# A change to a kernel

A Trainium2 kernel in Tile. Each change is traced through the code before it is run; then its result is given, and at the end why.

## The kernel

This version passes the check below. Parts that the changes do not touch are left out, as marked.

~~~python
from contextlib import ExitStack, nullcontext
import concourse.bass as bass
import concourse.tile as tile
from concourse import bass_isa, mybir
from concourse._compat import with_exitstack
from concourse.masks import make_identity
F32 = mybir.dt.float32
F32R = mybir.dt.float32r
BF16 = mybir.dt.bfloat16
U8 = mybir.dt.uint8
AF = mybir.ActivationFunctionType
ALU = mybir.AluOpType
AX = mybir.AxisListType
PSUM = bass.MemoryType.PSUM
P = 128
BN_EPS = 1e-6
LN_EPS = 1e-5
NEG_BIG = -9000000000000000.0
TINY = 1e-30
(G_ENC, B_ENC, MB_ENC, MG_ENC, MBETA_ENC, MB_DEC, MG_DEC, MBETA_DEC, Q_B, K_B) = range(10)
NPRM = 10
@with_exitstack
# ... lines 23 to 47 left out
):
    nc = tc.nc
    N, F = x.shape
    H = w0.shape[1]
    C = F // P
    NT = (N + P - 1) // P
    NFULL = N // P
    BLOCKS = [(i * P, min(P, N - i * P)) for i in range(NT)]
    BANK = 512
    Q = 32
    REST = N - NFULL * P
    assert 0 < REST <= Q and C * Q == P
    const = ctx.enter_context(tc.tile_pool(name="const", bufs=1))
    big = ctx.enter_context(tc.tile_pool(name="big", bufs=1))
    small = ctx.enter_context(tc.tile_pool(name="small", bufs=4))
    ident = const.tile([P, P], F32, name="ident")
    make_identity(nc, ident)
    prm_sb = const.tile([P, NPRM, C], F32, name="prm_sb")
    rdeg = const.tile([P, NT], F32, name="rdeg")
    ones = const.tile([P, P], F32, name="ones")
    nc.vector.memset(ones, 1.0)
    quarters = const.tile([P, C, Q], F32, name="quarters")
# ... lines 70 to 78 left out
    def rows_tile(name):
        return big.tile([P, NT, F], F32, tag="rows", name=name)
    def load_weight(pool, w, name):
        t = pool.tile([P, C, F], F32, tag=name, name=name)
        nc.sync.dma_start(t, w.rearrange("(c p) o -> p c o", p=P))
        return t
    def load_row(pool, v, name):
        t = pool.tile([P, F], F32, tag=name, name=name)
        nc.sync.dma_start(t, v.partition_broadcast(P))
        return t
    def inv_std(dst, var, eps):
        nc.vector.tensor_scalar(dst, var, eps, None, ALU.add)
        nc.scalar.activation(dst, dst, AF.Sqrt)
        nc.vector.reciprocal(dst, dst)
    def row_stats(y, n):
        st = small.tile([P, 6], F32, tag="ln_st", name="ln_st")
        nc.vector.bn_stats(st[:n], y)
        mv = small.tile([P, 2], F32, tag="ln_mv", name="ln_mv")
        nc.vector.bn_aggr(mv[:n], st[:n])
        rstd = small.tile([P, 1], F32, tag="ln_rstd", name="ln_rstd")
        inv_std(rstd[:n], mv[:n, 1:2], LN_EPS)
        return mv[:n, 0:1], rstd[:n]
    def layer_norm(dst, y, n):
        mean, rstd = row_stats(y, n)
        nc.vector.tensor_scalar(dst, y, mean, rstd, ALU.subtract, ALU.mult)
    def project_rows(ps, xt, w, n):
        for c in range(C):
            nc.tensor.matmul(ps[:n], xt[:, c, :n], w[:, c, :], start=(c == 0), stop=(c == C - 1))
    NHALF, HB, HP = 2, 3, 2
    HW = 2 * ((N + 3) // 4)
    assert HW <= HB * BANK and NT * P - N < P and NT % 2 == 0
    HSPAN = [(k * HW, min(HW, N - k * HW)) for k in range(NHALF)]
    BW = 2 * ((HW + 2 * HB - 1) // (2 * HB))
    HCH = [[(q * BW, min(BW, w - q * BW)) for q in range(HB)] for _, w in HSPAN]
    CHUNKS = [(h0 + q0, w) for (h0, _), ch in zip(HSPAN, HCH) for q0, w in ch]
    NCH = len(CHUNKS)
    PIECES = [(0, P), (P, CHUNKS[0][1] - P)] + CHUNKS[1:]
    SQ = 4
    SW = 2 * ((HW + 2 * SQ - 1) // (2 * SQ))
    SCH = [[(q * SW, min(SW, w - q * SW)) for q in range(SQ)] for _, w in HSPAN]
    BIG, GUARD = 1.0e30, 1.0 + 2.0**-21
    ORDER = list(range(NT // 2)) + [NT - 1] + list(range(NT // 2, NT - 1))
    ALONE, LAST = 3, 2
    assert ORDER.index(NT - 1) % 2 == ALONE % 2 == NT % 2 + 1
    KEPT = [(8, 11, 14, 18), (1, 4, 7, 9, 11, 14, 17, 20)]
    KEPT = [[ORDER[k] for k in places] for places in KEPT]
    zeros = const.tile([P, NT, NHALF], F32, name="zeros")
    nc.vector.memset(zeros, 0.0)
    dram = ctx.enter_context(tc.tile_pool(name="dram", bufs=1, space=bass.MemoryType.DRAM))
    adj_d = dram.tile([N, N], F32, name="adj_d")
    mqk_d = dram.tile([C, P, C, P], F32, name="mqk_d")
    wqT_d = dram.tile([P, C, P], F32, name="wqT_d")
    wkT_d = dram.tile([P, C, F], F32, name="wkT_d")
    qscale = float(1.0 / F**0.5)
    uq = const.tile([P, C], F32, name="uq")
    feats = ExitStack()
    pf = feats.enter_context(tc.tile_pool(name="feat", bufs=1, side="right"))
    with ExitStack() as l0:
        p0 = l0.enter_context(tc.tile_pool(name="l0", bufs=1))
        kept_d = {
            (hf, p, jt): dram.tile([P, HP, HW], F32, name=f"kept_{hf}_{p}_{jt}")
# ... lines 140 to 144 left out
        f1_d = dram.tile([H, N], F32, name="f1_d")
        SR = SQ * SW // 17
        assert SR <= P and SR * 17 == SQ * SW
        sum_d = dram.tile([H, NHALF, SQ, SW], F32, name="sum_d")
        rs_d = dram.tile([H, NHALF, SQ, SW], F32, name="rs_d")
        def feat_tile(name):
            return pf.tile([P, C, N], F32, tag="feat", name=name)
        ones32 = p0.tile([P, 32], F32, name="ones32")
        nc.vector.memset(ones32, 1.0)
        f2h = p0.tile([P, NT, H], F32, name="f2h")
        nc.vector.memset(f2h[:, NT - 1, :], 0.0)
        HR = (HB - 1) * Q + REST
        def copies(rows):
            for r in range(1, HB):
                nc.gpsimd.dma_start(rows[r * Q : r * Q + REST], rows[:REST])
        bm1 = p0.tile([P, C], F32, name="bm1")
        w0T_sb = p0.tile([P, H, P], F32, name="w0T_sb")
        xw = rows_tile("xw")
        xT_sb = feat_tile("xT_sb")
        def load_mlp(w, name):
            t = pf.tile([P, C, F], F32, tag="mlp_w", name=name)
            nc.sync.dma_start(t, w.rearrange("(c p) o -> p c o", p=P))
            return t
        def project(att, psum):
            held = pf.tile([P, C, F], F32, tag="mlp_w", name="held").rearrange("p c f -> p (c f)")
            w0x = held[:, : H * (P + 2)].rearrange("p (h e) -> p h e", h=H)
            v12 = att.tile([P, H, 2], F32, tag="v12", name="v12", bufs=1)
# ... lines 172 to 175 left out
            for ci, (c0, w) in enumerate(CHUNKS):
# ... lines 177 to 182 left out
                if HB <= ci and len(blocks) < 2:
                    j0 = P * len(blocks)
                    a = att.tile([P, HW], F32, tag="a", name="a", bufs=4)
                    nc.sync.dma_start(a[:, : HSPAN[0][1]], adjT[j0 : j0 + P, : HSPAN[0][1]])
                    blocks.append(a)
            nc.sync.dma_start(prm_sb, prm)
            pv = psum.tile([P, H, 2], F32, tag="psm0", name="pv")
# ... lines 190 to 196 left out
            stage, *f1b = [
                att.tile([P, HW], F32, tag="f1b", name=name, bufs=HP + 1)
                for name in ["f1_rows"] + ["f1b"] * HP
            ]
            def f1_rows(ci, dst):
                c0, w = CHUNKS[ci]
                pf = psum.tile([P, BANK], F32, tag=f"psm{ci % 2}", name="pf")
                for h in range(H):
                    nc.tensor.matmul(
                        pf[32 * h : 32 * h + 32, :w],
                        wv1[:, h, :],
                        xT_sb[:, h, c0 : c0 + w],
                        start=True,
                        stop=True,
                    )
                nc.vector.tensor_copy(dst[:, :w], pf[:, :w])
# ... lines 213 to 220 left out
            def values_of(jt):
                j0, n = BLOCKS[jt]
                pxw = psum.tile([P, H // HP, BANK], F32, tag=f"po{jt % HB}", name="pxw")
# ... lines 224 to 244 left out
            AT_ONCE = NT - 5
            for jt in range(AT_ONCE):
                values_of(jt)
            def rest(step):
                with tc.issue_after(step.ins):
                    for jt in range(AT_ONCE, NT):
                        values_of(jt)
                    for ci in range(HB, NCH):
                        c0, w = CHUNKS[ci]
                        f1c = att.tile([P, BW], F32, tag="rs", name="f1c")
                        f1_rows(ci, f1c)
                        nc.gpsimd.dma_start(f1_d[:, c0 : c0 + w], f1c[0 : 32 * H : 32, :w])
                    copies(xw[:, NT - 1, :])
                    copies(f2h[:, NT - 1, :])
                    nc.vector.tensor_scalar(bm1, prm_sb[:, MB_DEC, :], 1.0, None, ALU.subtract)
            return f1b, blocks, spread, rest
        def spread_sums(att, hf, p):
            w = HSPAN[hf][1]
            t = att.tile([P, HP, HW], F32, tag="rb", name="rb", bufs=1)
            src = rs_d[HP * p : HP * (p + 1), hf]
            even = (SQ - 1) * SW
            for k in range(HP):
# ... lines 267 to 270 left out
                nc.sync.dma_start(
                    t[:, k, even:w],
                    src[k, SQ - 1, SW - (w - even) :].partition_broadcast(P),
                )
            return t
        def attention_pass(values, first, att, psum, finish, f1b=None, blocks=(), spread=None, rest=None, taken={}):
            def count(hf, jt, att, a=None):
                h0, w = HSPAN[hf]
                j0, n = BLOCKS[jt]
                if a is None:
                    a = att.tile([P, HW], F32, tag="a", name="a", bufs=3)
                    nc.sync.dma_start(a[:n, :w], adj_d[j0 : j0 + n, h0 : h0 + w])
                z = att.tile([P, HW], U8, tag="z", name="z", bufs=1)
                nc.vector.tensor_scalar(
                    z[:n, :w],
                    a[:n, :w],
                    -0.5 * BIG,
                    None,
                    ALU.is_lt,
                    ALU.add,
                    accum_out=zeros[:n, jt, hf : hf + 1],
                )
            def form(hf, p, jt, att, prepare, f1b, tv):
                h0, w = HSPAN[hf]
                j0, n = BLOCKS[jt]
                src = adjT if prepare else adj_d
                if prepare and hf == 0 and jt < len(blocks):
                    a = blocks[jt]
                else:
                    a = att.tile([P, HW], F32, tag="a", name="a", bufs=4 if first else 3)
                    early = prepare and hf == 0 and jt < len(blocks) + 2
                    with tc.issue_after(spread.ins) if early else nullcontext():
                        loads.append(
                            nc.sync.dma_start(a[:n, :w], src[j0 : j0 + n, h0 : h0 + w])
                        )
                if n < P:
                    for r in range(HB):
                        if r > 0:
                            nc.sync.dma_start(
                                a[r * Q : r * Q + n, :w], src[j0 : j0 + n, h0 : h0 + w]
                            )
                        if r + 1 < HB:
                            nc.sync.dma_start(
                                a[r * Q + n : (r + 1) * Q, :w], src[: Q - n, h0 : h0 + w]
                            )
                    n = HR
                if prepare:
                    z = att.tile([P, HW], F32, tag="z", name="z", bufs=1)
                    nc.vector.tensor_scalar(z[:n, :w], a[:n, :w], 0.0, None, ALU.is_equal)
                    nc.vector.scalar_tensor_tensor(
                        a[:n, :w], z[:n, :w], -BIG, a[:n, :w], ALU.mult, ALU.add
                    )
                    m = BLOCKS[jt][1]
                    nc.gpsimd.dma_start(adj_d[j0 : j0 + m, h0 : h0 + w], a[:m, :w])
                turn = opening.get(jt) if prepare and hf == 0 else None
                for k in range(HP):
                    h = HP * p + k
                    with tc.issue_after(turn.ins) if turn else nullcontext():
                        tanh = nc.scalar.activation(
                            tv[:, k, :],
                            f1b[k][:n, :w],
                            AF.Tanh,
                            bias=f2h[:n, jt, h : h + 1],
                            scale=0.5,
                        )
                ab = a[:n, :w].unsqueeze(1).to_broadcast([n, HP, w])
                step = nc.vector.scalar_tensor_tensor(tv, tv, GUARD, ab, ALU.add, ALU.mult)
                exp = nc.scalar.activation(tv, tv, AF.Exp, scale=0.5)
                if not opening:
                    opening[1] = tanh
                if len(opening) < 4:
                    opening[len(opening) + 1] = exp
                if not first and p == (jt in KEPT[0]):
                    with tc.issue_after(step.ins):
                        count(hf, jt, att, a)
                return step
            def sum_tiles():
                return [
                    psum.tile([P, BANK], F32, tag=f"psm{k}", name="psm", bufs=1) for k in range(HP)
                ]
# ... lines 351 to 354 left out
            for hf, (h0, w) in enumerate(HSPAN):
                for p in range(H // HP):
                    prepare = first and p == 0
                    if f1b is None or not prepare or hf > 0:
# ... lines 359 to 362 left out
                        if first:
                            f1b = [
                                att.tile([P, HW], F32, tag="f1b", name="f1b", bufs=HP + 1)
# ... lines 366 to 370 left out
                        else:
                            both = att.tile([P, HP, HW], F32, tag="f1b", name="f1b", bufs=2)
# ... lines 373 to 377 left out
                    if first and rest is None:
                        sums = sum_tiles()
                    before = None
                    for place, jt in enumerate(ORDER):
                        n = BLOCKS[jt][1]
                        if place > (3 if first else 0) and later:
                            later.pop(0)()
                        t = att.tile([P, HP, HW], F32, tag="t", name="t", bufs=4)
                        tv = t[:n, :, :w]
                        kept = kept_d.get((hf, p, jt))
                        if kept is None or first:
                            rows = n if n == P else HR
                            with ExitStack() as order:
                                for ins in taken.values() if place == 2 else ():
                                    order.enter_context(tc.issue_after(ins.ins))
                                step = form(hf, p, jt, att, prepare, f1b, t[:rows, :, :w])
                            if rest is not None:
                                rest(step)
                                rest = None
                                sums = sum_tiles()
                            if kept is not None:
                                nc.gpsimd.dma_start(kept[:n, :, :w], tv)
                        else:
                            for r in range(0, P if n == P else HB * Q, P if n == P else Q):
                                nc.sync.dma_start(t[r : r + n, :, :w], kept[:n, :, :w])
                            if p == 0 and jt in KEPT[1]:
                                count(hf, jt, att)
                        if po is None:
                            both = [
                                psum.tile([P, HP, BANK], F32, tag=f"po{q}", name="po", bufs=1)
                                for q in range(HB)
                            ]
                            po = [both[q][:, k, :] for k in range(HP) for q in range(HB)]
                        for k in range(HP):
                            h = HP * p + k
                            for q, (q0, qw) in enumerate(HCH[hf]):
                                r = 0 if n == P else q * Q
                                nc.tensor.matmul(
                                    po[HB * k + q][:, :qw],
                                    values[r : r + n, jt, h * P : (h + 1) * P],
                                    t[r : r + n, k, q0 : q0 + qw],
# ... lines 419 to 421 left out
                        if not first:
                            continue
                        if prepare or not ALONE <= place < NT - LAST:
                            whole, m = [t[:, k, :] for k in range(HP)], n
                        elif n < P:
                            m = P
                            for k in range(HP):
                                nc.vector.tensor_tensor(
                                    whole[k][:n, :w], whole[k][:n, :w], tv[:, k, :], ALU.add
                                )
                        elif before is None:
                            before = t
                            continue
                        else:
                            whole, m = [], P
                            for k, tag in enumerate(("z", "pair")):
                                both = att.tile([P, HW], F32, tag=tag, name="pair", bufs=1)
# ... lines 439 to 457 left out
        def elu(pool, ps, w, bias=None, less=-1.0, dst=None, last=False):
            r = pool.tile([P, BW], F32, tag="elu_r", name="elu_r", bufs=4)[:, :w]
            m = pool.tile([P, BW], F32, tag="elu_m", name="elu_m", bufs=2)[:, :w]
# ... lines 461 to 464 left out
            if last:
                ready = small.tile([P, 1], F32, tag="ready", name="ready")
# ... lines 467 to 471 left out
        def stats_tile(name, k):
            return p0.tile([P, C, k, 6], F32, tag=name, name=name)
        def batch_scale(stats, gamma, name, more=0):
            mv = pf.tile([P, C, 2], F32, name=f"{name}_mv")
            for c in range(C):
                k = stats.shape[2] - (more if c + 1 < C else 0)
                nc.vector.bn_aggr(mv[:, c, :], stats[:, c, :k].rearrange("p k s -> p (k s)"))
            scale = pf.tile([P, C], F32, name=f"{name}_scale")
            inv_std(scale, mv[:, :, 1], BN_EPS)
            nc.vector.tensor_tensor(scale, scale, prm_sb[:, gamma, :], ALU.mult)
            return scale, mv[:, :, 0]
        ready = [None]
        def batch_shift(scale, mean, beta, name):
            shift = pf.tile([P, C], F32, name=f"{name}_shift")
            nc.vector.tensor_tensor(shift, mean, scale, ALU.mult)
            ready[0] = nc.vector.tensor_tensor(shift, prm_sb[:, beta, :], shift, ALU.subtract)
            return shift
# ... lines 489 to 504 left out
        bias = p0.tile([P, 2, C], F32, name="enc_bias")
        with (
            tc.tile_pool(name="att_a", bufs=2) as att,
            tc.tile_pool(name="ps_a", bufs=1, space=PSUM) as psum,
        ):
# ... lines 510 to 513 left out
            def keep(hf, p, po, sums):
# ... lines 515 to 524 left out
                sm = [att.tile([P, BW], F32, tag="rs", name="sm") for _ in range(HP)]
                if not final:
# ... lines 527 to 533 left out
                    few = att.tile([SR, HP, 17], F32, tag="few", name="few", bufs=1)
# ... lines 535 to 540 left out
                    def scaled(k, r, counted):
                        h = HP * p + k
                        q0, qw = SCH[hf][r]
                        dst = ft[:, h, h0 + q0 : h0 + q0 + qw]
                        if not counted:
                            nc.vector.tensor_tensor(dst, dst, rb[:, k, q0 : q0 + qw], ALU.mult)
                        else:
                            nc.vector.bn_stats(stats[:, h, SQ * hf + r, :], dst)
                    return [
                        lambda k=k, r=r, counted=counted: scaled(k, r, counted)
                        for k in range(HP)
                        for r in range(SQ)
                        for counted in (False, True)
                    ]
                sel = att.tile([P, HW], F32, tag="a", name="sel", bufs=4)
                for r in range(SQ):
                    nc.vector.tensor_copy(
                        sel[:, r * P : (r + 1) * P],
                        ident[:, 32 * r : 32 * r + 1].to_broadcast([P, P]),
                    )
                for k in range(HP):
# ... lines 562 to 565 left out
                    for r, (q0, qw) in enumerate(SCH[hf]):
                        pb = psum.tile(
# ... lines 568 to 587 left out
            for name, w in (("wq", wq), ("wk", wk)):
                for part in range(2):
                    tag = "z" if len(raws) == 3 else "a"
                    t = att.tile([P, HW], F32, tag=tag, name=name, bufs=1 if tag == "z" else 4)
# ... lines 592 to 599 left out
            for k, wt in enumerate((wqT, wkT)):
                for o in range(C):
                    slot = o % 2
                    tp = psum.tile([P, BANK], F32, tag=f"psm{slot}", name="tp_w", bufs=1)
# ... lines 604 to 611 left out
        with (
            tc.tile_pool(name="att_c", bufs=1) as att,
            tc.tile_pool(name="ps_c", bufs=1, space=PSUM) as psum,
        ):
            mqk = emb[:, NT - 3 * C : NT - 2 * C, :]
            def merged(c):
                ps = psum.tile([P, F], F32, tag="misc", name="ps_m", bufs=2)
                for o in range(C):
                    nc.tensor.matmul(
                        ps,
                        wqT[:, o, c * P : (c + 1) * P],
                        wkT[:, o, :],
                        start=(o == 0),
                        stop=(o == C - 1),
                    )
                nc.scalar.activation(mqk[:, c, :], ps, AF.Copy, scale=qscale)
# ... lines 628 to 630 left out
            pm = small_product(
                psum.tile([P, F], F32, tag="misc", name="ps_shift", bufs=2),
# ... lines 633 to 656 left out
            pu = small_product(
                psum.tile([P, F], F32, tag="misc", name="ps_u", bufs=2),
# ... lines 659 to 664 left out
            for ci, (c0, w) in enumerate(CHUNKS):
                pss = []
                for o in range(C):
                    if o % HP == 0:
                        slot = (C * ci + o) // HP % HB
                        pair = psum.tile([P, HP, BANK], F32, tag=f"po{slot}", name="ps_mlp")
# ... lines 671 to 689 left out
                while turned < NT and sum(BLOCKS[turned]) <= c0 + w:
                    j0, n = BLOCKS[turned]
                    tp = psum.tile([P, C, P], F32, tag="misc", name="tp_emb", bufs=2)
# ... lines 693 to 726 left out
            def load_x(x_held, ci):
                c0, w = PIECES[ci]
                nc.sync.dma_start(
                    x_held[ci], xT[:, c0 : c0 + w].rearrange("(c p) j -> p c j", p=P)
                )
            def decode(hf, p, po, rb):
                h0, w = HSPAN[hf]
                if p == 0:
                    linked = att.tile([P, HW], BF16, tag="linked", name="linked")
# ... lines 736 to 743 left out
                def take(k, q):
                    h = HP * p + k
                    q0, qw = HCH[hf][q]
                    nc.vector.scalar_tensor_tensor(
                        t[:, h, q0 : q0 + qw],
                        po[HB * k + q][:, :qw],
                        scale2[:, h : h + 1],
                        rb[:, k, q0 : q0 + qw],
                        ALU.mult,
                        ALU.mult,
                    )
                def shifted(k, q):
                    h = HP * p + k
                    q0, qw = HCH[hf][q]
                    y = t[:, h, q0 : q0 + qw]
                    nc.vector.scalar_tensor_tensor(
                        y, y, shift2[:, h : h + 1], linked[:, q0 : q0 + qw], ALU.add, ALU.mult
                    )
                def turn(k, q):
                    h = HP * p + k
                    q0, qw = HCH[hf][q]
                    y = t[:, h, q0 : q0 + qw]
                    ps = po[HB * k + q]
                    if not final:
                        ps = psum.tile([P, BANK], F32, tag="misc", name="ps_y", bufs=2)
                    nc.tensor.matmul(ps[:, :qw], w0T_sb[:, h, :], y, start=True, stop=True)
                    elu(att, ps[:, :qw], qw, dst=y)
                def mlp(q, o, st, wide, part=None):
# ... lines 772 to 776 left out
                    ps = psum.tile([P, BANK], F32, tag="misc", name="ps_dec", bufs=2)
# ... lines 778 to 786 left out
                    if wide:
                        if o == 0:
                            st["r"] = att.tile([P, HP, HW], F32, tag="t", name="r_dec", bufs=4)
# ... lines 790 to 801 left out
                    def add(dst, y, r, o, nth):
                        nc.vector.tensor_tensor(dst, y, r, ALU.add)
                        nc.vector.bn_stats(stats[:, o, nth, :], dst)
# ... lines 805 to 816 left out
                def after(k, q):
                    shifted(k, q)
                    turn(k, q)
# ... lines 820 to 832 left out
                def begin(q):
                    for k in range(HP):
                        take(k, q)
                    for k in range(HP):
                        shifted(k, q)
                def turns(q):
                    for k in range(HP):
                        turn(k, q)
# ... lines 841 to 863 left out
                rest = [
                    att.tile([P, HP, HW], F32, tag="t", name=name, bufs=4).rearrange(
# ... lines 866 to 872 left out
                w1_sb = pf.tile([P, C, F], F32, tag="mlp_w", name="w1_sb")
# ... lines 874 to 893 left out
        dsum = small.tile([P, NT], F32, tag="dsum", name="dsum")
# ... lines 895 to 900 left out
    with (
        tc.tile_pool(name="l1", bufs=1) as p1,
        tc.tile_pool(name="l1ps", bufs=2, space=PSUM) as psum,
        ExitStack() as main,
    ):
        hid_hi = p1.tile([P, NT, F], F32R, name="hid_hi")
        hid_lo = p1.tile([P, NT, F], F32R, name="hid_lo")
        nc.gpsimd.memset(hid_hi[:, NT - 1, :].bitcast(F32), 0.0)
        work = main.enter_context(tc.tile_pool(name="l1w", bufs=2))
        with tc.tile_pool(name="l1a", bufs=1) as pre:
# ... lines 911 to 914 left out
            for ci, (c0, w) in enumerate(PIECES):
# ... lines 916 to 925 left out
                while turned < NT and sum(BLOCKS[turned]) <= c0 + w:
                    it = turned
                    i0, n = BLOCKS[it]
                    tp = psum.tile([P, C, P], F32, tag="po0", name="tp_out")
                    for c in range(C):
                        nc.tensor.transpose(tp[:n, c, :], ot[:, c, i0 : i0 + n], ident)
                    ps = psum.tile([P, F], F32, tag="po1", name="ps_hid")
# ... lines 933 to 935 left out
                    less = small.tile([P, 1], F32, tag="less", name="less")
                    nc.vector.tensor_scalar(less[:n], mean, rstd, -1.0, ALU.mult, ALU.mult)
                    nc.scalar.activation(xs[:n, it, :], rows, AF.Identity, bias=less[:n], scale=rstd)
                    full = pre.tile([P, F], F32, tag="full", name="full")
# ... lines 940 to 953 left out
        pw2 = l2_weights.enter_context(tc.tile_pool(name="l2wt", bufs=1, side="right"))
        G = 4
        later = []
        for g in range(0, NT, G):
# ... lines 958 to 965 left out
            pos = {
                it: psum.tile([P, F], F32, tag=f"po{it - g}", name="ps_nb", bufs=1 + (it - g < 2))
                for it in group
            }
            for jt, (j0, m) in enumerate(BLOCKS):
# ... lines 971 to 973 left out
                raw = work.tile([P, G * P], F32, tag="raw", name="raw", bufs=5)
                a = work.tile([P, G * P], F32R, tag="at", name="at", bufs=3)
# ... lines 976 to 1003 left out
    featp = ctx.enter_context(tc.tile_pool(name="featp", bufs=1))
    GROUP = 3
    lonely = NT % GROUP == 1
    GROUPS = [list(range(g, min(g + GROUP, NT))) for g in range(0, NT - lonely, GROUP)]
    if lonely:
        GROUPS[-1].append(NT - 1)
    GSPAN = [(g[0] * P, sum(BLOCKS[it][1] for it in g)) for g in GROUPS]
    GW = max(w for _, w in GSPAN)
    GB = max(len(g) for g in GROUPS)
    def key_tile(name):
        t = featp.tile([P, C, NFULL * P + Q], F32, tag="keys", name=name)
        nc.vector.memset(t[:, :, N:], 0.0)
        return t
    def transpose_block(psum, dst, it, copy):
        n = BLOCKS[it][1]
        tp = psum.tile([P, C, P], F32, tag="tp", name="tp")
        for c in range(C):
            nc.tensor.transpose(
                tp[:, c, :n], xs[:n, it, c * P : (c + 1) * P], ident[:n, :n]
            )
        copy(dst, tp[:, :, :n])
    def project_wide(psum, w, xt, width, put):
        for o in range(C):
            ps = psum.tile([P, BANK], F32, tag="tp", name="ps_wide")
            for c in range(C):
                nc.tensor.matmul(
                    ps[:, :width],
                    w(c, o),
                    xt(c),
                    start=(c == 0),
                    stop=(c == C - 1),
                )
            put(o, ps[:, :width])
    AHEAD = 3
    def softmax_layer(
        att, psum, later, keys, values, query, score, weigh, finish, after=None, sums=None
    ):
        mirror = after is None
        HOME = {it: gi for gi, group in enumerate(GROUPS) for it in group}
        def key_order(gi):
            late = list(range(NFULL // 2)) + [NT - 1] + list(range(NFULL // 2, NFULL))
            if not mirror:
                return late if gi else list(range(NFULL - 1)) + [NT - 1, NFULL - 1]
            early = [jt for jt in late if HOME[jt] < gi]
            late = [jt for jt in late if HOME[jt] >= gi]
            place = {jt: (k + 0.5) / len(early) for k, jt in enumerate(early)}
            place |= {jt: (k + 0.5) / len(late) for k, jt in enumerate(late)}
            return sorted(place, key=place.get)
        kept = {
            (g, gi): dram.tile([GSPAN[gi][1], GSPAN[g][1]], F32, name=f"scores_{g}_{gi}")
# ... lines 1054 to 1057 left out
        def last_values():
            t = att.tile([P, F], F32, tag="values4", name="values4", bufs=1)
            for c in range(C):
                nc.gpsimd.dma_start(t[c * Q : c * Q + REST], values[:REST, NT - 1, :])
            values4.append(t)
        def load_a(gi, jt):
            c0, w = GSPAN[gi]
            j0, m = BLOCKS[jt]
            a = att.tile([P, GW], F32, tag="a", name="a_cols", bufs=5)
            if m < P:
                nc.vector.memset(a, 0.0)
            for r in range(0, P, P if m == P else Q):
                nc.sync.dma_start(a[r : r + m, :w], adjT[j0 : j0 + m, c0 : c0 + w])
            return a
        def load_kept(gi, jt):
            g = HOME[jt]
            src = kept[g, gi][:, j_in(jt)]
            s = att.tile([P, GB, P], F32, tag="sm", name="s_kept", bufs=3)
            full = sum(BLOCKS[it][1] == P for it in GROUPS[gi])
            nc.sync.dma_start(
                s[:, :full, :], src[: full * P].rearrange("(b p) j -> p b j", p=P)
            )
            for b in range(full, len(GROUPS[gi])):
                n = BLOCKS[GROUPS[gi][b]][1]
                nc.sync.dma_start(s[:n, b, :], src[b * P : b * P + n])
            return s
        def j_in(jt):
            b = jt - GROUPS[HOME[jt]][0]
            return slice(b * P, b * P + BLOCKS[jt][1])
        def one_score(st, k):
# ... lines 1088 to 1091 left out
            ps = psum.tile([P, BANK], F32, tag="ps_s", name="ps_s")
# ... lines 1093 to 1099 left out
            elif m == P:
# ... lines 1101 to 1117 left out
                if after_own:
                    s = att.tile([P, GROUP * P], F32, tag="sraw", name="s_own", bufs=3)
# ... lines 1120 to 1123 left out
            else:
                parts = psum.tile([P, BANK], F32, tag="tp", name="ps_parts")
# ... lines 1126 to 1133 left out
            e = att.tile([P, GW], F32, tag="e", name="e", bufs=NT + AHEAD + 2)
# ... lines 1135 to 1137 left out
            if mirror and HOME[jt] > gi:
                s = att.tile([P, GROUP * P], F32, tag="sraw", name="s_raw", bufs=3)
# ... lines 1140 to 1143 left out
            if k == 1:
                st["mx"] = att.tile([P, GW], F32, tag="mx", name="mx", bufs=1)
# ... lines 1146 to 1151 left out
        def spread_max(st):
# ... lines 1153 to 1156 left out
            tp = psum.tile([P, C, P], F32, tag="tp", name="tp_mx")
            nm = small.tile([P, GB], F32, tag="nm", name="nm")
            dg = att.tile([P, GB, P], F32, tag="dg", name="dg", bufs=1)
# ... lines 1160 to 1177 left out
            pb = psum.tile([P, BANK], F32, tag="tp", name="pb")
# ... lines 1179 to 1190 left out
            st["nmax"] = att.tile([P, GW], F32, tag="nmax", name="nmax", bufs=2)
            nc.scalar.copy(st["nmax"][:, :w], pb[:, :w])
        def one_exp(st, k):
# ... lines 1194 to 1199 left out
            if k == 0:
                st["acc"] = att.tile([P, GW], F32, tag="acc", name="acc", bufs=2)
# ... lines 1202 to 1207 left out
        def one_sum(st, k):
# ... lines 1209 to 1212 left out
            if k == 0:
                st["po"] = [
                    psum.tile([P, F], F32, tag=f"po{(GROUP * gi + b) % C}", name="po", bufs=1)
                    for b in range(C if after is not None else len(GROUPS[gi]))
                ]
            def product(out, lhsT, rhs):
                nc.tensor.matmul(out, lhsT, rhs, start=(k == 0), stop=(k == NT - 1))
# ... lines 1220 to 1237 left out
            if NT - 1 in GROUPS[gi]:
                waiting = st.setdefault("waiting", [])
                waiting.append((e, jt))
                if len(waiting) == C or k == NT - 1:
                    for c, (e, jt) in enumerate(waiting):
                        m = BLOCKS[jt][1]
                        nth = k + 1 - len(waiting) + c
# ... lines 1245 to 1252 left out
        def end(st):
# ... lines 1254 to 1260 left out
            pr = psum.tile([P, BANK], F32, tag="tp", name="pr")
# ... lines 1262 to 1270 left out
            rs = small.tile([P, GB], F32, tag="rs", name="rs")
            for b, it in enumerate(GROUPS[gi]):
                n = BLOCKS[it][1]
                nc.vector.reciprocal(rs[:n, b : b + 1], pr[:n, b : b + 1])
                if after is None and it == NT - 1:
                    po = att.tile([P, F], F32, tag="values4", name="po4", bufs=1)
                    nc.scalar.copy(po, st["po"][b])
                    ps = psum.tile([P, F], F32, tag="tp", name="ps_po4")
# ... lines 1279 to 1286 left out
                if it == NT - 1:
                    held = []
                    def project_parts(b=b):
                        ps = psum.tile([P, F], F32, tag="tp", name="ps_o4")
# ... lines 1291 to 1298 left out
                        po = att.tile([P, F], F32, tag="values4", name="po4", bufs=1)
                        nc.scalar.copy(po, ps)
                        held.append(po)
                    def project_sum(b=b, it=it, n=n):
                        ps = psum.tile([P, F], F32, tag="tp", name="ps_o")
                        nc.tensor.matmul(
                            ps[:n], quarters[:, Q - REST : Q], held[0], start=True, stop=True
                        )
                        finish(it, ps[:n], rs[:n, b : b + 1])()
# ... lines 1308 to 1310 left out
                def project(b=b, it=it, n=n):
                    ps = psum.tile([P, F], F32, tag="tp", name="ps_o")
                    for c in range(C):
                        nc.tensor.matmul(
                            ps[:n],
                            oT[:, c, b * P : b * P + n],
                            after()[:, c, :],
                            start=(c == 0),
                            stop=(c == C - 1),
                        )
                    finish(it, ps[:n], rs[:n, b : b + 1])()
# ... lines 1322 to 1324 left out
        def score_step(t):
            gi, k = divmod(t, NT)
            if k == 0:
                states[gi] = {"gi": gi, "e": [], "q": query(gi), "order": key_order(gi)}
            one_score(states[gi], k)
            if k == 0 and gi > 0:
                spread_max(states[gi - 1])
            if t == total - 1:
                spread_max(states[gi])
        def sum_step(t):
            gi, k = divmod(t, NT)
            if t == 0:
                last_values()
                one_exp(states[0], 0)
            if t + 1 < total:
                one_exp(states[(t + 1) // NT], (t + 1) % NT)
            one_sum(states[gi], k)
            if k == NT - 1:
                end(states.pop(gi))
# ... lines 1344 to 1346 left out
    store = l2_values.enter_context(tc.tile_pool(name="store", bufs=1))
    sup = store.tile([P, NT, F], F32, name="sup")
    natt = const.tile([P, NT], F32, name="natt")
    nc.vector.memset(natt, -3.0e38)
    with (
        tc.tile_pool(name="l2w", bufs=2) as work,
        tc.tile_pool(name="l2ps", bufs=4, space=PSUM) as psum,
    ):
        for gi, group in enumerate(GROUPS):
# ... lines 1356 to 1358 left out
            xt = work.tile([P, C, GW], F32, tag="xt", name="xt_g")
# ... lines 1360 to 1369 left out
            for b, it in enumerate(group):
                n = BLOCKS[it][1]
                ps = psum.tile([P, F], F32, tag="pr", name="ps_sup")
# ... lines 1373 to 1381 left out
                xn = work.tile([P, F], F32, tag="xn", name="xn")
# ... lines 1383 to 1392 left out
        m1 = small.tile([P, 1], F32, tag="m1", name="m1")
        nc.vector.tensor_reduce(m1, natt, AX.X, ALU.max)
        m2 = small.tile([P, 1], F32, tag="m2", name="m2")
        nc.gpsimd.partition_all_reduce(m2, m1, P, bass_isa.ReduceOp.max)
        nc.vector.tensor_scalar(m2, m2, -1.0, None, ALU.mult)
        s1 = small.tile([P, 1], F32, tag="s1", name="s1")
        nc.scalar.activation(natt, natt, AF.Exp, bias=m2, accum_out=s1)
        s2 = small.tile([P, 1], F32, tag="s2", name="s2")
# ... lines 1401 to 1404 left out
    with (
        tc.tile_pool(name="att", bufs=2) as att,
        tc.tile_pool(name="att_ps", bufs=2, space=PSUM) as psum,
    ):
        neg_big = att.tile([P, 1], F32, name="neg_big", bufs=1)
        nc.vector.memset(neg_big, NEG_BIG)
        later = []
        def masked(e, ps, a):
            nc.scalar.activation(a, a, AF.Identity, bias=neg_big[: a.shape[0]], scale=1.0e30)
            nc.vector.scalar_tensor_tensor(e, a, NEG_BIG, ps, ALU.max, ALU.min)
        def times_adj(e, a):
            nc.vector.tensor_tensor(e, e, a, ALU.mult)
        def finish2(it, po, rs):
            i0, n = BLOCKS[it]
            y = xs[:n, it, :]
            nc.vector.tensor_tensor(rs, rs, natt[:n, it : it + 1], ALU.mult)
            nc.vector.scalar_tensor_tensor(y, po, rs, y, ALU.mult, ALU.add)
            def rest():
                layer_norm(y, y, n)
                transpose_block(psum, hT[:, :, i0 : i0 + n], it, nc.scalar.copy)
            return rest
# ... lines 1426 to 1435 left out
        )
        def room(first, blocks, *shape):
            t = sup[:, first : first + blocks, :].rearrange("p t f -> p (t f)")
            size = 1
            for d in shape:
                size *= d
            t = t[:, :size]
            return t.rearrange("p (c w) -> p c w", c=shape[0]) if len(shape) > 1 else t
        weights = {}
        def weights3():
            mqk = []
            for o in range(C):
                if o + 1 < C:
                    t = att.tile([P, GB, P], F32, tag="sm", name=f"mqk{o}", bufs=3)
                    nc.sync.dma_start(t[:, :C, :], mqk_d[o])
                    mqk.append([t[:, c, :] for c in range(C)])
                else:
                    mqk.append([])
                    for c in range(0, C, 2):
                        t = att.tile([P, GROUP * P], F32, tag="sraw", name=f"mqk{o}", bufs=3)
# ... lines 1456 to 1461 left out
        def values3():
            wv_sb = room(8, 4, C, F)
            nc.sync.dma_start(wv_sb, wv.rearrange("(c p) o -> p c o", p=P))
            bv_sb = room(12, 1, F)
            nc.sync.dma_start(bv_sb, bv.partition_broadcast(P))
            weights.update(wv=wv_sb, bv=bv_sb)
# ... lines 1468 to 1480 left out
        def biased(e, ps, a):
            nc.vector.scalar_tensor_tensor(e, a, 2.0, ps, ALU.mult, ALU.add)
        def finish3(it, po, rs):
            i0, n = BLOCKS[it]
            y = room(17 + it % 4, 1, F)
            nc.gpsimd.tensor_tensor(y[:n], xs[:n, it, :], weights["bv"][:n], ALU.add)
            nc.vector.scalar_tensor_tensor(y[:n], po, rs, y[:n], ALU.mult, ALU.add)
            def rest():
                layer_norm(y[:n], y[:n], n)
                queue = nc.sync if it in GROUPS[-1] else nc.gpsimd
                queue.dma_start(out[i0 : i0 + n, :], y[:n])
            return rest
# ... lines 1493 to 1530 left out
    def cols(v):
        return np.asarray(v).reshape(4, 128).T
# ... lines 1533 to 1568 left out
def kernel(**inputs):
# ... lines 1570 to 1574 left out
    for name, a in _laid_out(inputs).items():
        a = np.ascontiguousarray(a)
        arrays[f"in_{name}_dram"] = a
        args.append(
            nc.dram_tensor(
# ... lines 1580 to 1582 left out
    args.append(
        nc.dram_tensor("out_0_dram", inputs["x"].shape, F32, kind="ExternalOutput").ap()
# ... lines 1585 to 1590 left out
~~~

## The check

Each version is built for the chip and then run in the instruction-level simulator with its race detector on. The run must end, and the outputs must be finite and agree with the reference within bounds. A version can fail by a data race, a semaphore race, a deadlock, NaN or inf, wrong values, a read of memory that it has not written, or a refusal by the build. The simulator fills memory that was never written with NaN and refuses most reads of bytes that still belong to an earlier tile. Tile gives a tile its slot at its first write; tiles of one tag take their slots in the order in which the code first writes them, while other ready work may be reordered; a deadlock over slots is found when the kernel is built. The race detector takes semaphore waits and drains, with what follows from them, as order. Queue order serves between TensorE's matmuls and transposes, except in the row-tile case below; on another engine it does not order a compute instruction's write after an earlier compute instruction's read, whatever the distance. It also counts as data races, when nothing orders them, two engines on one PSUM bank and 32-partition quadrant, reads included; two matmuls from different row tiles of one tiling mode into one bank and quadrant; and two Pool instructions in which different Q7 cores both read or both write the same 16 partitions, the cores being counted from each operand's start partition. A wait on an engine's compute instruction covers its earlier compute instructions. Most reads of SBUF or PSUM bytes last written under another tensor's name are refused, padding included.

## Change 1, to the kernel above

~~~diff
--- before.py
+++ after.py
@@ -113,6 +113,7 @@
     CHUNKS = [(h0 + q0, w) for (h0, _), ch in zip(HSPAN, HCH) for q0, w in ch]
     NCH = len(CHUNKS)
     PIECES = [(0, P), (P, CHUNKS[0][1] - P)] + CHUNKS[1:]
+    FEW = [[(q * Q, h0 + q0 + qw - BW, BW - qw, q0, qw) for q, (q0, qw) in enumerate(ch)] for (h0, _), ch in zip(HSPAN, HCH)]
     SQ = 4
     SW = 2 * ((HW + 2 * SQ - 1) // (2 * SQ))
     SCH = [[(q * SW, min(SW, w - q * SW)) for q in range(SQ)] for _, w in HSPAN]
@@ -122,6 +123,7 @@
     assert ORDER.index(NT - 1) % 2 == ALONE % 2 == NT % 2 + 1
     KEPT = [(8, 11, 14, 18), (1, 4, 7, 9, 11, 14, 17, 20)]
     KEPT = [[ORDER[k] for k in places] for places in KEPT]
+    assert all(NT - 1 in kept for kept in KEPT)
     zeros = const.tile([P, NT, NHALF], F32, name="zeros")
     nc.vector.memset(zeros, 0.0)
     dram = ctx.enter_context(tc.tile_pool(name="dram", bufs=1, space=bass.MemoryType.DRAM))
@@ -157,6 +159,10 @@
         def copies(rows):
             for r in range(1, HB):
                 nc.gpsimd.dma_start(rows[r * Q : r * Q + REST], rows[:REST])
+        own = p0.tile([P, HB, 32], F32, name="own")
+        nc.vector.memset(own, 0.0)
+        for q in range(HB):
+            nc.vector.memset(own[q * Q : q * Q + REST, q, :], 1.0)
         bm1 = p0.tile([P, C], F32, name="bm1")
         w0T_sb = p0.tile([P, H, P], F32, name="w0T_sb")
         xw = rows_tile("xw")
@@ -182,7 +188,7 @@
                     nc.sync.dma_start(w0x[:, :, :P], w0)
                 if HB <= ci and len(blocks) < 2:
                     j0 = P * len(blocks)
-                    a = att.tile([P, HW], F32, tag="a", name="a", bufs=4)
+                    a = att.tile([P, HB * BW], F32, tag="a", name="a", bufs=4)
                     nc.sync.dma_start(a[:, : HSPAN[0][1]], adjT[j0 : j0 + P, : HSPAN[0][1]])
                     blocks.append(a)
             nc.sync.dma_start(prm_sb, prm)
@@ -278,7 +284,7 @@
                 h0, w = HSPAN[hf]
                 j0, n = BLOCKS[jt]
                 if a is None:
-                    a = att.tile([P, HW], F32, tag="a", name="a", bufs=3)
+                    a = att.tile([P, HB * BW], F32, tag="a", name="a", bufs=3)
                     nc.sync.dma_start(a[:n, :w], adj_d[j0 : j0 + n, h0 : h0 + w])
                 z = att.tile([P, HW], U8, tag="z", name="z", bufs=1)
                 nc.vector.tensor_scalar(
@@ -297,22 +303,29 @@
                 if prepare and hf == 0 and jt < len(blocks):
                     a = blocks[jt]
                 else:
-                    a = att.tile([P, HW], F32, tag="a", name="a", bufs=4 if first else 3)
+                    a = att.tile([P, HB * BW], F32, tag="a", name="a", bufs=4 if first else 3)
                     early = prepare and hf == 0 and jt < len(blocks) + 2
                     with tc.issue_after(spread.ins) if early else nullcontext():
-                        loads.append(
-                            nc.sync.dma_start(a[:n, :w], src[j0 : j0 + n, h0 : h0 + w])
+                        if n == P:
+                            loads.append(
+                                nc.sync.dma_start(a[:n, :w], src[j0 : j0 + n, h0 : h0 + w])
+                            )
+                few = n < P
+                if few:
+                    w = BW
+                    for r, c0, *_ in FEW[hf]:
+                        load = nc.sync.dma_start(
+                            a[r : r + n, :w], src[j0 : j0 + n, c0 : c0 + w]
                         )
-                if n < P:
-                    for r in range(HB):
-                        if r > 0:
-                            nc.sync.dma_start(
-                                a[r * Q : r * Q + n, :w], src[j0 : j0 + n, h0 : h0 + w]
-                            )
-                        if r + 1 < HB:
-                            nc.sync.dma_start(
-                                a[r * Q + n : (r + 1) * Q, :w], src[: Q - n, h0 : h0 + w]
-                            )
+                        end = min(r + Q, HR)
+                        if end > r + n:
+                            nc.sync.dma_start(a[r + n : end, :w], src[: Q - n, c0 : c0 + w])
+                        nc.sync.dma_start(
+                            a[r:end, w : (1 + HP) * w].rearrange("p (k c) -> p k c", k=HP),
+                            f1_d[HP * p : HP * (p + 1), c0 : c0 + w].partition_broadcast(end - r),
+                        )
+                    loads.append(load)
+                    f1b = [a[:, (1 + k) * w : (2 + k) * w] for k in range(HP)]
                     n = HR
                 if prepare:
                     z = att.tile([P, HW], F32, tag="z", name="z", bufs=1)
@@ -321,7 +334,14 @@
                         a[:n, :w], z[:n, :w], -BIG, a[:n, :w], ALU.mult, ALU.add
                     )
                     m = BLOCKS[jt][1]
-                    nc.gpsimd.dma_start(adj_d[j0 : j0 + m, h0 : h0 + w], a[:m, :w])
+                    if few:
+                        for r, _, off, q0, qw in FEW[hf]:
+                            nc.gpsimd.dma_start(
+                                adj_d[j0 : j0 + m, h0 + q0 : h0 + q0 + qw],
+                                a[r : r + m, off : off + qw],
+                            )
+                    else:
+                        nc.gpsimd.dma_start(adj_d[j0 : j0 + m, h0 : h0 + w], a[:m, :w])
                 turn = opening.get(jt) if prepare and hf == 0 else None
                 for k in range(HP):
                     h = HP * p + k
@@ -383,23 +403,22 @@
                         if place > (3 if first else 0) and later:
                             later.pop(0)()
                         t = att.tile([P, HP, HW], F32, tag="t", name="t", bufs=4)
-                        tv = t[:n, :, :w]
+                        rows, width = (n, w) if n == P else (HR, BW)
+                        tv = t[:rows, :, :width]
                         kept = kept_d.get((hf, p, jt))
                         if kept is None or first:
-                            rows = n if n == P else HR
                             with ExitStack() as order:
                                 for ins in taken.values() if place == 2 else ():
                                     order.enter_context(tc.issue_after(ins.ins))
-                                step = form(hf, p, jt, att, prepare, f1b, t[:rows, :, :w])
+                                step = form(hf, p, jt, att, prepare, f1b, tv)
                             if rest is not None:
                                 rest(step)
                                 rest = None
                                 sums = sum_tiles()
                             if kept is not None:
-                                nc.gpsimd.dma_start(kept[:n, :, :w], tv)
+                                nc.gpsimd.dma_start(kept[:rows, :, :width], tv)
                         else:
-                            for r in range(0, P if n == P else HB * Q, P if n == P else Q):
-                                nc.sync.dma_start(t[r : r + n, :, :w], kept[:n, :, :w])
+                            nc.sync.dma_start(tv, kept[:rows, :, :width])
                             if p == 0 and jt in KEPT[1]:
                                 count(hf, jt, att)
                         if po is None:
@@ -411,24 +430,44 @@
                         for k in range(HP):
                             h = HP * p + k
                             for q, (q0, qw) in enumerate(HCH[hf]):
-                                r = 0 if n == P else q * Q
+                                r, _, off, *_ = (0, 0, q0) if n == P else FEW[hf][q]
                                 nc.tensor.matmul(
                                     po[HB * k + q][:, :qw],
                                     values[r : r + n, jt, h * P : (h + 1) * P],
-                                    t[r : r + n, k, q0 : q0 + qw],
+                                    t[r : r + n, k, off : off + qw],
                                     start=(place == 0),
                                     stop=(place == NT - 1),
                                 )
                         if not first:
+                            continue
+                        if prepare and n < P:
+                            for k in range(HP):
+                                for quarter, (q0, qw) in enumerate(SCH[hf]):
+                                    lo, hi = q0 + qw - SW, q0 + qw
+                                    for r, _, off, p0, pw in FEW[hf]:
+                                        x, y = max(lo, p0), min(hi, p0 + pw)
+                                        if x < y:
+                                            nc.tensor.matmul(
+                                                sums[k][
+                                                    32 * quarter : 32 * quarter + 32,
+                                                    x - lo : y - lo,
+                                                ],
+                                                own[:HR, r // Q, :],
+                                                t[:HR, k, off + x - p0 : off + y - p0],
+                                                start=False,
+                                                stop=False,
+                                            )
                             continue
                         if prepare or not ALONE <= place < NT - LAST:
                             whole, m = [t[:, k, :] for k in range(HP)], n
                         elif n < P:
                             m = P
                             for k in range(HP):
-                                nc.vector.tensor_tensor(
-                                    whole[k][:n, :w], whole[k][:n, :w], tv[:, k, :], ALU.add
-                                )
+                                for r, _, off, q0, qw in FEW[hf]:
+                                    sums_of = whole[k][r : r + n, q0 : q0 + qw]
+                                    nc.vector.tensor_tensor(
+                                        sums_of, sums_of, t[r : r + n, k, off : off + qw], ALU.add
+                                    )
                         elif before is None:
                             before = t
                             continue
@@ -552,7 +591,7 @@
                         for r in range(SQ)
                         for counted in (False, True)
                     ]
-                sel = att.tile([P, HW], F32, tag="a", name="sel", bufs=4)
+                sel = att.tile([P, HB * BW], F32, tag="a", name="sel", bufs=4)
                 for r in range(SQ):
                     nc.vector.tensor_copy(
                         sel[:, r * P : (r + 1) * P],
@@ -588,7 +627,8 @@
             for name, w in (("wq", wq), ("wk", wk)):
                 for part in range(2):
                     tag = "z" if len(raws) == 3 else "a"
-                    t = att.tile([P, HW], F32, tag=tag, name=name, bufs=1 if tag == "z" else 4)
+                    width = HW if tag == "z" else HB * BW
+                    t = att.tile([P, width], F32, tag=tag, name=name, bufs=1 if tag == "z" else 4)
                     t = t[:, : half * F].rearrange("p (c o) -> p c o", c=half)
                     nc.sync.dma_start(
                         t,
~~~

### Trace

1. The hunks in order.
- `FEW` is a new table per half.
- An assert requires that NT-1 is in both `KEPT` lists.
- `own` is a new tile `[P, HB, 32]` in pool l0, set by VectorE memsets.
- Tag "a" widens from HW to HB*BW in `project`, `count`, `form`, `sel` and the wq/wk loads.
- `form`: for the short block, three chunks are loaded at partitions 0, 32 and 64, and f1 goes into the free columns of `a`; `w` becomes BW and `f1b` is rebound.
- The `adj_d` store of the short block becomes three DMAs.
- `tv` becomes `t[:rows, :, :width]`, and the kept store and load use that shape.
- The value matmuls read column `off`.
- New `sums` matmuls use `own`, and the non-prepare add of the short block goes per chunk.

2. Numbers. N is not printed. A case that meets the asserts is N = 2708: NT = 22, NFULL = 21, REST = 20, HW = 2*677 = 1354, BW = 2*(1359//6) = 452, HB*BW = 1356, HR = 84. HSPAN is (0,1354),(1354,1354) and HCH is (0,452),(452,452),(904,450). `FEW[0]` is (0,0,0,0,452), (32,452,0,452,452), (64,902,2,904,450). For half 1 the last source column is 2256+452 = 2708 = N. Every slice stays in range and in its half.

3. Is every row of `a` that is read also written? r = 0: end 32, adjacency rows 0..19 and padding 20..31 from `src[: Q - n]` (12 rows). r = 32: end 64, likewise. r = 64: end = min(96,84) = 84, and `end > r + n` is false. So rows 0..83, columns 0..451 are written. The f1 DMA fills `a[r:end, 452:1356]` as `[end-r, 2, 452]`, and its source is `f1_d[2p:2p+2, c0:c0+452]` broadcast, the same shape. `f1b[k][:n, :w]` then reads columns 452..903 and 904..1355, all written.

4. Is `f1_d` written before the read? The second half's chunks are stored by `nc.gpsimd.dma_start(f1_d[:, c0 : c0 + w], ...)` inside `rest`, traced at place 0 of the first round. The first half's store would lie in the left-out part of `project`, so no printed line shows it. `f1_d` covers all N columns while `rest` starts at HB, and `project` holds a `stage` tile named "f1_rows"; nothing printed contradicts a store there. ORDER puts block 21 at place 11, well after. `f1_d` is a tracked DRAM tile, so store and load get a semaphore, which the Trainium skill asks for between a DMA and another that reads its result.

5. `adj_d`. With `prepare`, the stores take `a[r:r+20, off:off+qw]` to columns h0+q0 onward: 0..451, 452..903 and 904..1353 (off = 2 skips the two overlap columns). The half is covered once. At p = 1 the loads from `adj_d` at columns 902..1353 find both chunks' stores, and rows 0..11 were stored by block 0. Closed.

6. Form's operands. `z`, `a[:84,:452]`, `tv` `[84,2,452]` and `ab` `[84,2,452]` agree. The bias `f2h[:84, 21, h]` was zeroed over all partitions and copied to 32 and 64. Padding rows therefore give finite values. A zero adjacency becomes -1e30, GUARD keeps the factor positive, and exp gives 0. No NaN arises.

7. Can `count` receive a folded `a`? It runs only under `not first`. KEPT places 11 in both lists map to `ORDER[11]` = NT-1, which the new assert checks. The comprehension of `kept_d` is partly unseen; the lines `p == (jt in KEPT[0])` and `p == 0 and jt in KEPT[1]` fit KEPT indexed by p. So the second pass loads block 21 from kept for both p, and `count(hf, jt, att)` makes its own full-width load of 20 rows.

8. Kept transfer. Store `kept[:84,:,:452]` from tv; load the same region into `t[:84,:,:452]`. The old code copied 20 rows three times; now the three chunks lie in place already. Every value matmul reads `t[r:r+20, k, off:off+qw]`: r = 64 reads columns 2..451, inside 452. For full blocks the tuple (0,0,q0) gives off = q0, so they are unchanged. Stationary rows `values[r:r+n]` keep matching the same r.

9. Value matmuls and PSUM. Row tiles 0, 32 and 64 write `po[HB*k+q]`, and each (k,q) has its own bank through `both[q][:, k, :]`. No two row tiles share a bank.

10. Do the new sums matmuls cover each column once? SW = 2*(1361//8) = 340; SCH starts are 0, 340, 680 and 1020 (width 334). Quarter 0: 0..339 from chunk 0. Quarter 1: 340..451 and 452..679. Quarter 2: 680..903 and 904..1019 (t columns 2..117). Quarter 3: lo = 1014, hi = 1354, t columns 112..451. `spread_sums` reads the last quarter from `SW - (w - even)` = 6, agreeing with lo = 1014. The six overlap columns are simply in both quarters.

11. Is `own` right? It is zeroed, then ones go to rows 0..19, 32..51 and 64..83 of its three columns groups. `own[:84, r//32, :]` selects only chunk r's true rows; other rows are finite times zero. The contraction starts at partition 0 with 84 rows, so it is not on another row tile than a full block's sums. The output is 32 partitions at 32*quarter.

12. Do `start=False, stop=False` lose a sum? Place 11 is neither first nor last, and earlier prepare blocks give matmuls to the same regions. Their flags are in left-out lines; the passing code must open the group before place 11 for its result to hold. As the Trainium skill states for PSUM, a matmul without the first flag adds where the bit is set, and partial columns are allowed. The `continue` skips only the body's remainder for that block.

13. Non-prepare sum, p = 1. `whole` is the pair from places 9 and 10. The add takes `whole[k][r:r+20, q0:q0+qw]` with `t[r:r+20, k, off:off+qw]`; both start in the same quadrant. Each column gets its 20 rows exactly once, and a column sum over P rows does not care which rows hold them.

14. Names. The starred `_` target beside `_` is legal Python. `p0`, `x` and `y` become locals of `attention_pass`. Would a use of the pool `p0` there break? The printed lines allocate from `att` and `psum` only. Also `end` and `f1b` are local to `form`.

15. Space and slots. Tag "a" goes from 5416 to 5424 bytes per slot; with 32-byte padding both are 5440. `own` adds 384 bytes per partition; the total cannot be formed. Tag "a" keeps its tiles in the same order, and no added load waits on a later tile.

16. Weighing. No printed line yields a fault. The riskiest new access is the read of `f1_d` into `a`, closed for half 1 by the store in `rest` and for half 0 only by an unseen store. The 384 bytes are a smaller doubt. The forecast is that the check is passed.

Verdict before the run: it passes the check (chance of passing: 83 in 100).

### Result

The version passed the check.

## Why change 1 passed

A near version failed with a data race:

~~~text
PsumBankConflict: PSUM bank conflict (core 0): PE WRITE(psm_385) and the earlier PE WRITE(psm_385) both use PSUM bank 0, partitions 32-63, and nothing orders them: the earlier instruction is PE instruction #278 and engine PE is only synchronized with PE instructions through #228. PSUM collision: two Tensor Engine matmuls from different row tiles (stationary operands at SBUF partitions 0 and 32, tiling mode 32x32) write the same PSUM bank quadrant (partitions 32-63 and 32-63) without ordering. The PE array runs different row tiles of one tiling mode concurrently; on trn2 this is NRT error 1004 (PSUM_COLLISION) at 4 or more fp32 columns per matmul and silently wrong sums at 1-2 columns.
[cut]
~~~

From that version to this one:

~~~diff
--- before.py
+++ after.py
@@ -160,4 +160,8 @@
             for r in range(1, HB):
                 nc.gpsimd.dma_start(rows[r * Q : r * Q + REST], rows[:REST])
+        own = p0.tile([P, HB, 32], F32, name="own")
+        nc.vector.memset(own, 0.0)
+        for q in range(HB):
+            nc.vector.memset(own[q * Q : q * Q + REST, q, :], 1.0)
         bm1 = p0.tile([P, C], F32, name="bm1")
         w0T_sb = p0.tile([P, H, P], F32, name="w0T_sb")
@@ -449,6 +453,6 @@
                                                     x - lo : y - lo,
                                                 ],
-                                                ones32[r : r + n],
-                                                t[r : r + n, k, off + x - p0 : off + y - p0],
+                                                own[:HR, r // Q, :],
+                                                t[:HR, k, off + x - p0 : off + y - p0],
                                                 start=False,
                                                 stop=False,
~~~

The riskiest place is the new denominator matmuls of the short block. A quarter of `SCH` can straddle two chunks: with the trace's assumed N = 2708, quarter 1 (340..679) takes 340..451 from chunk 0 and 452..679 from chunk 1. Both writes land in one bank of `sums[k]`, partitions 32-63.

The near version fed them `ones32[r : r + n]` and `t[r : r + n, ...]`, so their operands started at partitions 0 and 32. Its message names that: "stationary operands at SBUF partitions 0 and 32, tiling mode 32x32", bank 0, partitions 32-63. That they are quarter 1's two matmuls is likely, from the partitions. The rule is in the message and in the Trainium skill's PSUM page: different row tiles of one tiling mode must not write one bank and quadrant unordered. Queue order does not serve there.

This version passes `own[:HR, r // Q, :]` and `t[:HR, k, ...]`. Every such matmul starts at partition 0 with 84 rows, so queue order serves. The chunk is chosen by the ones in `own`, set only in rows `q * Q : q * Q + REST` of column group q. The other rows count zero times a finite value: `tv` is formed over all HR rows, and the padding rows are loaded too.

On a chip. No chip run of this version is shown, and a pass in the simulator leaves that open.

The trace in hindsight. The forecast was right. Step 11 decided it: 84 rows from partition 0, so no other row tile, with zeros in `own` removing foreign rows. It compared them with "a full block's sums" and did not ask about two chunks meeting in one quarter, although step 10 had counted that overlap (340..451 and 452..679). Step 16 ranked the `f1_d` read as riskiest; the near version's run points at the sums matmuls.

Steps 4 and 12 rested on left-out lines (the first-half `f1_d` store, the flags that open the group), step 7 on a partly unseen `kept_d`, step 2 on an assumed N. The pass settles, for the simulator, that `f1_d` is written in time and that the space suffices.

To carry over. When a change splits an accumulation into matmuls whose operands start at different 32-row partitions, check whether any two write the same PSUM bank and quadrant; selecting rows with a zero-one stationary operand over one common row range keeps them on one row tile, provided the unselected rows are finite.
